# Splitting the 125-row DMA transfers (x tiles, count and bias blocks, outputs) into 112-row and 13-row parts, with the semaphore counts that go with them

A Trainium2 kernel in raw Bass, reviewed for correctness before it was run.

## The reference

~~~python
import numpy as np
import jax
import jax.numpy as jnp
def _softmax(x, axis=-1):
    return jax.nn.softmax(x, axis=axis)
def _gelu(x):
    return jax.nn.gelu(x, approximate=True)
def _silu(x):
    return jax.nn.silu(x)
def _sigmoid(x):
    return jax.nn.sigmoid(x)
def _layernorm(x, axis=-1, eps=1e-05):
    m = jnp.mean(x, axis=axis, keepdims=True)
    v = jnp.var(x, axis=axis, keepdims=True)
    return (x - m) / jnp.sqrt(v + eps)
def _scatter_add(tgt, idx, src, axis=0):
    return tgt.at[idx].add(src)
def _segment_sum(src, seg, n):
    return jax.ops.segment_sum(src, seg, n)
kernel_name = 'mk_gnn_preln_d2_gnn_r8_460af6'
def setup_inputs(seed: int=0):
    np.random.seed(seed)
    _w = jnp.asarray
    def _rec_inputs():
        import jax
        import jax.numpy as jnp
        _gk = jax.random.key(seed)
        x = -0.0002949 + 1 * jax.random.normal(jax.random.fold_in(_gk, 1), (1250, 512), jnp.float32)
        _s = jax.random.randint(jax.random.fold_in(_gk, 2), (10000,), 0, 1250, jnp.int32)
        _d = jax.random.randint(jax.random.fold_in(_gk, 3), (10000,), 0, 1250, jnp.int32)
        _loop = jnp.arange(1250, dtype=jnp.int32)
        src = jnp.concatenate([_s, _d, _loop])
        dst = jnp.concatenate([_d, _s, _loop])
        _o = jnp.argsort(dst, stable=True)
        src = src[_o]
        dst = dst[_o]
        node_vec1 = jax.random.uniform(jax.random.fold_in(_gk, 12), (1250, 1), jnp.float32, 0.0, 0.999957)
        return (x, src, dst, node_vec1)
    x, src, dst, node_vec1 = _rec_inputs()
    def _L0_gnn_setup():
        import jax, jax.numpy as jnp
        import numpy as np
        N_NODES = 40962
        LATENT_DIM = 512
        N_EDGES = 81924
        NUM_BLOCKS = 4
        NUM_HEADS = 4
        NUM_FREQ = 32
        BASE_PERIOD = 16
        NOISE_EMB_DIM = 16
        EPS = 1e-05
        def _cond_layer_norm(x, cond, sw, sb, bw, bb):
            mu = jnp.mean(x, axis=-1, keepdims=True)
            var = jnp.var(x, axis=-1, keepdims=True)
            xn = (x - mu) * jax.lax.rsqrt(var + EPS)
            scale = cond @ sw + sb
            bias = cond @ bw + bb
            return xn * (1.0 + scale) + bias
        def _sparse_attention(x, src, dst, wq, bq, wk, bk, wv, bv, wo, bo):
            N, D = x.shape
            H, Dh = (NUM_HEADS, D // NUM_HEADS)
            q = (x @ wq + bq).reshape(N, H, Dh) * Dh ** (-0.5)
            k = (x @ wk + bk).reshape(N, H, Dh)
            v = (x @ wv + bv).reshape(N, H, Dh)
            scores = jnp.einsum('ehd,ehd->eh', q[src], k[dst])
            smax = jax.ops.segment_max(scores, src, num_segments=N)
            ex = jnp.exp(scores - smax[src])
            denom = jax.ops.segment_sum(ex, src, num_segments=N)
            attn = ex / denom[src]
            out = jax.ops.segment_sum(attn[:, :, None] * v[dst], src, num_segments=N)
            return out.reshape(N, D) @ wo + bo
        def _forward(x, edge_index, noise_levels, f_w1, f_b1, f_w2, f_b2, s1_w, s1_b, b1_w, b1_b, wq, bq, wk, bk, wv, bv, wo, bo, s2_w, s2_b, b2_w, b2_b, m_w1, m_b1, m_w2, m_b2):
            src, dst = (edge_index[0], edge_index[1])
            freqs = jnp.arange(1, NUM_FREQ + 1, dtype=x.dtype) * (2.0 * np.pi / BASE_PERIOD)
            ph = noise_levels * freqs
            emb = jnp.concatenate([jnp.sin(ph), jnp.cos(ph)], axis=-1)
            cond = jax.nn.silu(emb @ f_w1 + f_b1) @ f_w2 + f_b2
            for i in range(NUM_BLOCKS):
                y = _cond_layer_norm(x, cond, s1_w[i], s1_b[i], b1_w[i], b1_b[i])
                y = _sparse_attention(y, src, dst, wq[i], bq[i], wk[i], bk[i], wv[i], bv[i], wo[i], bo[i])
                x = x + y
                y = _cond_layer_norm(x, cond, s2_w[i], s2_b[i], b2_w[i], b2_b[i])
                y = jax.nn.relu(y @ m_w1[i] + m_b1[i]) @ m_w2[i] + m_b2[i]
                x = x + y
            return x
        key = jax.random.key(seed)
        ks = jax.random.split(key, 20)
        def w(k, shape, s=0.02):
            return jax.random.normal(k, shape, dtype=jnp.float32) * s
        D, B, C = (LATENT_DIM, NUM_BLOCKS, NOISE_EMB_DIM)
        z = lambda *s: jnp.zeros(s, jnp.float32)
        return {'latent_mesh_nodes': jax.random.normal(ks[0], (N_NODES, D), dtype=jnp.float32), 'edge_index': jax.random.randint(ks[1], (2, N_EDGES), 0, N_NODES, dtype=jnp.int32), 'noise_levels': jax.random.uniform(ks[2], (N_NODES, 1), dtype=jnp.float32), 'f_w1': w(ks[3], (2 * NUM_FREQ, C)), 'f_b1': z(C), 'f_w2': w(ks[4], (C, C)), 'f_b2': z(C), 's1_w': w(ks[5], (B, C, D)), 's1_b': z(B, D), 'b1_w': w(ks[6], (B, C, D)), 'b1_b': z(B, D), 'wq': w(ks[7], (B, D, D)), 'bq': z(B, D), 'wk': w(ks[8], (B, D, D)), 'bk': z(B, D), 'wv': w(ks[9], (B, D, D)), 'bv': z(B, D), 'wo': w(ks[10], (B, D, D)), 'bo': z(B, D), 's2_w': w(ks[11], (B, C, D)), 's2_b': z(B, D), 'b2_w': w(ks[12], (B, C, D)), 'b2_b': z(B, D), 'm_w1': w(ks[13], (B, D, D)), 'm_b1': z(B, D), 'm_w2': w(ks[14], (B, D, D)), 'm_b2': z(B, D)}
    _L0_gnn_all = _L0_gnn_setup()
    _L0_gnn_in = {k: v for k, v in _L0_gnn_all.items() if k in ('f_w1', 'f_b1', 'f_w2', 'f_b2', 's1_w', 's1_b', 'b1_w', 'b1_b', 'wq', 'bq', 'wk', 'bk', 'wv', 'bv', 'wo', 'bo', 's2_w', 's2_b', 'b2_w', 'b2_b', 'm_w1', 'm_b1', 'm_w2', 'm_b2')}
    del _L0_gnn_all
    def _L1_gnn_setup():
        import jax, jax.numpy as jnp
        import numpy as np
        N, E, D = (6250, 18750, 512)
        def _gcn_conv(x, src, dst, W, b, n):
            h = x @ W
            deg = jax.ops.segment_sum(jnp.ones_like(dst, dtype=x.dtype), dst, num_segments=n)
            dis = jnp.where(deg > 0, jax.lax.rsqrt(jnp.maximum(deg, 1.0)), 0.0)
            norm = dis[src] * dis[dst]
            msg = h[src] * norm[:, None]
            out = jax.ops.segment_sum(msg, dst, num_segments=n)
            return out + b
        key = jax.random.key(seed)
        k = jax.random.split(key, 6)
        x = jax.random.normal(k[0], (N, D), dtype=jnp.float32)
        edge_index = jax.random.randint(k[1], (2, E), 0, N, dtype=jnp.int64)
        s = 1.0 / np.sqrt(D)
        W1 = jax.random.uniform(k[2], (D, D), dtype=jnp.float32, minval=-s, maxval=s)
        b1 = jnp.zeros((D,), dtype=jnp.float32)
        W2 = jax.random.uniform(k[3], (D, D), dtype=jnp.float32, minval=-s, maxval=s)
        b2 = jnp.zeros((D,), dtype=jnp.float32)
        return {'x': x, 'edge_index': edge_index, 'W1': W1, 'b1': b1, 'W2': W2, 'b2': b2}
    _L1_gnn_all = _L1_gnn_setup()
    _L1_gnn_in = {k: v for k, v in _L1_gnn_all.items() if k in ('W1', 'b1', 'W2', 'b2')}
    del _L1_gnn_all
    return {'x': x, 'src': src, 'dst': dst, 'node_vec1': node_vec1, 'L0_gnn_f_w1': _L0_gnn_in['f_w1'], 'L0_gnn_f_b1': _L0_gnn_in['f_b1'], 'L0_gnn_f_w2': _L0_gnn_in['f_w2'], 'L0_gnn_f_b2': _L0_gnn_in['f_b2'], 'L0_gnn_s1_w': _L0_gnn_in['s1_w'], 'L0_gnn_s1_b': _L0_gnn_in['s1_b'], 'L0_gnn_b1_w': _L0_gnn_in['b1_w'], 'L0_gnn_b1_b': _L0_gnn_in['b1_b'], 'L0_gnn_wq': _L0_gnn_in['wq'], 'L0_gnn_bq': _L0_gnn_in['bq'], 'L0_gnn_wk': _L0_gnn_in['wk'], 'L0_gnn_bk': _L0_gnn_in['bk'], 'L0_gnn_wv': _L0_gnn_in['wv'], 'L0_gnn_bv': _L0_gnn_in['bv'], 'L0_gnn_wo': _L0_gnn_in['wo'], 'L0_gnn_bo': _L0_gnn_in['bo'], 'L0_gnn_s2_w': _L0_gnn_in['s2_w'], 'L0_gnn_s2_b': _L0_gnn_in['s2_b'], 'L0_gnn_b2_w': _L0_gnn_in['b2_w'], 'L0_gnn_b2_b': _L0_gnn_in['b2_b'], 'L0_gnn_m_w1': _L0_gnn_in['m_w1'], 'L0_gnn_m_b1': _L0_gnn_in['m_b1'], 'L0_gnn_m_w2': _L0_gnn_in['m_w2'], 'L0_gnn_m_b2': _L0_gnn_in['m_b2'], 'L1_gnn_W1': _L1_gnn_in['W1'], 'L1_gnn_b1': _L1_gnn_in['b1'], 'L1_gnn_W2': _L1_gnn_in['W2'], 'L1_gnn_b2': _L1_gnn_in['b2']}
def reference(x, src, dst, node_vec1, L0_gnn_f_w1, L0_gnn_f_b1, L0_gnn_f_w2, L0_gnn_f_b2, L0_gnn_s1_w, L0_gnn_s1_b, L0_gnn_b1_w, L0_gnn_b1_b, L0_gnn_wq, L0_gnn_bq, L0_gnn_wk, L0_gnn_bk, L0_gnn_wv, L0_gnn_bv, L0_gnn_wo, L0_gnn_bo, L0_gnn_s2_w, L0_gnn_s2_b, L0_gnn_b2_w, L0_gnn_b2_b, L0_gnn_m_w1, L0_gnn_m_b1, L0_gnn_m_w2, L0_gnn_m_b2, L1_gnn_W1, L1_gnn_b1, L1_gnn_W2, L1_gnn_b2):
    import jax
    import jax.numpy as jnp
    def _L0_gnn_ref(latent_mesh_nodes, edge_index, noise_levels, f_w1, f_b1, f_w2, f_b2, s1_w, s1_b, b1_w, b1_b, wq, bq, wk, bk, wv, bv, wo, bo, s2_w, s2_b, b2_w, b2_b, m_w1, m_b1, m_w2, m_b2):
        import jax, jax.numpy as jnp
        import numpy as np
        N_NODES = 40962
        LATENT_DIM = 512
        N_EDGES = 81924
        NUM_BLOCKS = 4
        NUM_HEADS = 4
        NUM_FREQ = 32
        BASE_PERIOD = 16
        NOISE_EMB_DIM = 16
        EPS = 1e-05
        def _cond_layer_norm(x, cond, sw, sb, bw, bb):
            mu = jnp.mean(x, axis=-1, keepdims=True)
            var = jnp.var(x, axis=-1, keepdims=True)
            xn = (x - mu) * jax.lax.rsqrt(var + EPS)
            scale = cond @ sw + sb
            bias = cond @ bw + bb
            return xn * (1.0 + scale) + bias
        def _sparse_attention(x, src, dst, wq, bq, wk, bk, wv, bv, wo, bo):
            N, D = x.shape
            H, Dh = (NUM_HEADS, D // NUM_HEADS)
            q = (x @ wq + bq).reshape(N, H, Dh) * Dh ** (-0.5)
            k = (x @ wk + bk).reshape(N, H, Dh)
            v = (x @ wv + bv).reshape(N, H, Dh)
            scores = jnp.einsum('ehd,ehd->eh', q[src], k[dst])
            smax = jax.ops.segment_max(scores, src, num_segments=N)
            ex = jnp.exp(scores - smax[src])
            denom = jax.ops.segment_sum(ex, src, num_segments=N)
            attn = ex / denom[src]
            out = jax.ops.segment_sum(attn[:, :, None] * v[dst], src, num_segments=N)
            return out.reshape(N, D) @ wo + bo
        def _forward(x, edge_index, noise_levels, f_w1, f_b1, f_w2, f_b2, s1_w, s1_b, b1_w, b1_b, wq, bq, wk, bk, wv, bv, wo, bo, s2_w, s2_b, b2_w, b2_b, m_w1, m_b1, m_w2, m_b2):
            src, dst = (edge_index[0], edge_index[1])
            freqs = jnp.arange(1, NUM_FREQ + 1, dtype=x.dtype) * (2.0 * np.pi / BASE_PERIOD)
            ph = noise_levels * freqs
            emb = jnp.concatenate([jnp.sin(ph), jnp.cos(ph)], axis=-1)
            cond = jax.nn.silu(emb @ f_w1 + f_b1) @ f_w2 + f_b2
            for i in range(NUM_BLOCKS):
                y = _cond_layer_norm(x, cond, s1_w[i], s1_b[i], b1_w[i], b1_b[i])
                y = _sparse_attention(y, src, dst, wq[i], bq[i], wk[i], bk[i], wv[i], bv[i], wo[i], bo[i])
                x = x + y
                y = _cond_layer_norm(x, cond, s2_w[i], s2_b[i], b2_w[i], b2_b[i])
                y = jax.nn.relu(y @ m_w1[i] + m_b1[i]) @ m_w2[i] + m_b2[i]
                x = x + y
            return x
        return _forward(latent_mesh_nodes, edge_index, noise_levels, f_w1, f_b1, f_w2, f_b2, s1_w, s1_b, b1_w, b1_b, wq, bq, wk, bk, wv, bv, wo, bo, s2_w, s2_b, b2_w, b2_b, m_w1, m_b1, m_w2, m_b2)
    def _L1_gnn_ref(x, edge_index, W1, b1, W2, b2):
        import jax, jax.numpy as jnp
        import numpy as np
        N, E, D = (6250, 18750, 512)
        def _gcn_conv(x, src, dst, W, b, n):
            h = x @ W
            deg = jax.ops.segment_sum(jnp.ones_like(dst, dtype=x.dtype), dst, num_segments=n)
            dis = jnp.where(deg > 0, jax.lax.rsqrt(jnp.maximum(deg, 1.0)), 0.0)
            norm = dis[src] * dis[dst]
            msg = h[src] * norm[:, None]
            out = jax.ops.segment_sum(msg, dst, num_segments=n)
            return out + b
        n = x.shape[0]
        loops = jnp.arange(n, dtype=edge_index.dtype)
        src = jnp.concatenate([edge_index[0], loops])
        dst = jnp.concatenate([edge_index[1], loops])
        h = _gcn_conv(x, src, dst, W1, b1, n)
        h = jax.nn.relu(h)
        return _gcn_conv(h, src, dst, W2, b2, n)
    edge_index = jnp.stack([src, dst])
    h = jnp.maximum(_layernorm(x, axis=-1), 0.0)
    x = x + _L0_gnn_ref(h, edge_index, node_vec1, L0_gnn_f_w1, L0_gnn_f_b1, L0_gnn_f_w2, L0_gnn_f_b2, L0_gnn_s1_w, L0_gnn_s1_b, L0_gnn_b1_w, L0_gnn_b1_b, L0_gnn_wq, L0_gnn_bq, L0_gnn_wk, L0_gnn_bk, L0_gnn_wv, L0_gnn_bv, L0_gnn_wo, L0_gnn_bo, L0_gnn_s2_w, L0_gnn_s2_b, L0_gnn_b2_w, L0_gnn_b2_b, L0_gnn_m_w1, L0_gnn_m_b1, L0_gnn_m_w2, L0_gnn_m_b2)
    h = jnp.maximum(_layernorm(x, axis=-1), 0.0)
    x = x + _L1_gnn_ref(h, edge_index, L1_gnn_W1, L1_gnn_b1, L1_gnn_W2, L1_gnn_b2)
    return x
_drawn_inputs = setup_inputs
def setup_inputs(seed=0):
    import zlib
    import numpy as np
    out = dict(_drawn_inputs(seed))
    spreads = {'L0_gnn_f_b1': (0.0, 0.8),
     'L0_gnn_f_b2': (0.0, 0.8),
     'L0_gnn_s1_b': (0.0, 0.744),
     'L0_gnn_b1_b': (0.0, 0.289),
     'L0_gnn_bq': (0.0, 0.8),
     'L0_gnn_bk': (0.0, 0.8),
     'L0_gnn_bv': (0.0, 0.1),
     'L0_gnn_bo': (0.0, 0.1),
     'L0_gnn_s2_b': (0.0, 0.45),
     'L0_gnn_b2_b': (0.0, 0.432),
     'L0_gnn_m_b1': (0.0, 0.1),
     'L0_gnn_m_b2': (0.0, 0.1),
     'L1_gnn_b1': (0.0, 0.341),
     'L1_gnn_b2': (0.0, 0.1)}
    factors = {'node_vec1': 8.0,
     'L0_gnn_f_w1': 8.0,
     'L0_gnn_f_w2': 8.0,
     'L0_gnn_s1_w': 8.0,
     'L0_gnn_b1_w': 8.0,
     'L0_gnn_wq': 4.653,
     'L0_gnn_wk': 4.522,
     'L0_gnn_s2_w': 8.0,
     'L0_gnn_b2_w': 8.0}
    for name, (base, spread) in spreads.items():
        noise = np.random.default_rng([zlib.crc32(name.encode()), seed]).standard_normal(out[name].shape)
        drawn = base * np.exp(spread * noise) if base else spread * noise
        out[name] = jnp.asarray(drawn.astype(out[name].dtype))
    for name, factor in factors.items():
        out[name] = (out[name] * factor).astype(out[name].dtype)
    return out
~~~

## The kernel before

This version passed the check below.

Parts that the change does not touch are left out, as marked.

~~~python
from contextlib import ExitStack
import concourse.bass as bass
from concourse import mybir
ALU = mybir.AluOpType
ACT = mybir.ActivationFunctionType
F32 = mybir.dt.float32
F32R = mybir.dt.float32r
F16 = mybir.dt.float16
BF16 = mybir.dt.bfloat16
I32 = mybir.dt.int32
AX_X = mybir.AxisListType.X
N = 1250
D = 512
E = 21250
L = 4
H = 4
DH = D // H
C = 16
NFREQ = 32
T = 125
NT = N // T
W = 2 * T
NC = NT // 2
KD = D // 128
EC = E // T
QUAD = 4
ECP = EC + QUAD
KC = 96
UNITS = 2 * H
EPS = 1e-5
SCALE = DH ** -0.5
BIG = 1e38
FLOOR = 1e30
MAGIC = 1.5 * 2.0 ** 23
COLS = [(0, 512), (512, 1024), (1024, N)]
PIECES = [(0, 4), (4, 8), (8, NT)]
AHEAD = 2
AHEAD_OF = "sb y yT yTp zC v_e ct ct_t ct_e bst_out bmask bdone ttr Te zB k_e Tp cnt_out q_st qg wa vt".split()
LOW_ROWS = 112
def build(nc, x, src, dst, node_vec1, f_w1, f_b1, f_w2, f_b2, s1_w, s1_b, b1_w, b1_b, wq, bq, wk, bk, wv, bv,
          wo, bo, s2_w, s2_b, b2_w, b2_b, m_w1, m_b1, m_w2, m_b2, g_W1, g_b1, g_W2, g_b2, out):
    counts_dram = nc.dram_tensor("counts_scratch", [N, N], F32, kind="Internal").ap()
    q_dram = nc.dram_tensor("q_scratch", [NC, 128, KD * W], F32, kind="Internal").ap()
    bias_dram = nc.dram_tensor("edge_bias_scratch", [N, N], F32, kind="Internal").ap()
    with ExitStack() as ctx:
# ... lines 46 to 58 left out
        def sem(name):
            return ctx.enter_context(nc.semaphore(name))
# ... lines 61 to 63 left out
        V = place("V", [T, 2, NT, D], F32R, r_kv + 2 * 4 * KD * N)
        pbuf = sb("pbuf", [T, 2 * N])
        P = pbuf[:, :].rearrange("p (b n) -> p b n", b=2)
# ... lines 67 to 69 left out
        PT = place("PT", [T, 2, 2, NT, W], F32R, r_pt)
        wa = place("wa", [128, 3, 2, KD, D], F32R, r_pt)
        WV, WK, WQ = (wa[:, i] for i in range(3))
# ... lines 73 to 76 left out
        WO = wm[:, 0]
# ... lines 78 to 125 left out
        late = packer(r_kv, kv_end)
        counts = late("counts", [T, NT, N])
        disb = late("disb", [128, N])
        aggT = late("aggT", [128, KD, N])
# ... lines 130 to 133 left out
        diags = late2("diags", [T, N])
        xs = late2("xs", [T, 2, D])
        early = packer(r_kv, kv_end - (4 * N + 24))
        early2 = packer(r_bt, r_bt + 2 * 4 * N)
# ... lines 138 to 150 left out
        condT = early("condT", [C + 1, N])
        cblk = place("cblk", [T, NT, T], F32, kv_end - (4 * N + 24))
        early4 = packer(r_wm, r_wm + 4 * 3 * KD * D)
        blk_max = early4("blk_max", [T, NT, T])
        blk_mask = early4("blk_mask", [T, NT, T])
        blk_ln = early4("blk_ln", [T, NT, T])
        blk_bias = early4("blk_bias", [T, NT, T])
        ct = pbuf[:, 0:N]
        early3 = packer(r_qg, r_qg + 2 * 4 * KD * W)
# ... lines 160 to 176 left out
        tab0 = early("tab0", [1, NT], I32)
        ps = ctx.enter_context(nc.psum_tensor("ps", [128, 8, 512], F32))
        psf = ps[:, :, :].rearrange("p b n -> p (b n)")
        ps_S = psf[0:T, 0:N]
        ps_sb = ps[0:T, 0:4, :].rearrange("p (u a) n -> p u a n", u=2)
        ps_T = ps[:, 3:6, :]
        ps_yT = ps[:, 4:6, :]
        ps_q = ps[:, 6:8, :]
        s = {}
        for name in ("x_ld edge_ld small_ld brow_ld ident consts edge_f edge_t edgeT brow_t cols emb_u emb_r emb_f emb emb_h "
                     "h1 cond_mm condT rm rel cand cand_t red red_t tab prefix tabi onehot oh_used ct_mm ct ct_t ct_e "
                     "i_st bmax bln bmask bdone bst_out cnt_out condS0 condS lnhi lnS onesr "
                     "bn stats lnv r0 nw xn sb ysc y yTp yT condc condc_used "
                     "ldA ldLN ldO ldM q_mm q_e k_mm k_e v_mm v_e "
                     "zb zm S ttr exp dmx rden P Tp Te PV oT wo_mm zB st0 st1 qg qgh q_st q_ld khi vt vhi Thi wa_hi wa wm_hi wmS yThi hhi hraw ldG "
                     "h_mm h_e o_mm zC "
                     "g_cnt g_x g_xz g_A g_dg g_diag g_bc g_disb g_hs_mm g_hs g_ag g_agd g_agT g_ft g_fin g_fz g_out z0 settled").split():
            s[name] = sem(name)
        block = ctx.enter_context(nc.Block())
        def rows(ap2):
            return ((0, LOW_ROWS), (LOW_ROWS, T))
        def settled(eng):
            eng.sem_inc(s["settled"], 1)
        @block.sync
        def _(sp):
            sp.dma_start(edge_i[0:128, 0, :], src[0:128 * T].rearrange("(j p) -> j p", p=T)).then_inc(s["edge_ld"], 16)
            sp.dma_start(edge_i[0:EC - 128, 1, :], src[128 * T:E].rearrange("(j p) -> j p", p=T)).then_inc(s["edge_ld"], 16)
            sp.dma_start(edge_i[0:128, 2, :], dst[0:128 * T].rearrange("(j p) -> j p", p=T)).then_inc(s["edge_ld"], 16)
            sp.dma_start(edge_i[0:EC - 128, 3, :], dst[128 * T:E].rearrange("(j p) -> j p", p=T)).then_inc(s["edge_ld"], 16)
            sp.dma_start(nb[:, :], node_vec1.rearrange("n a -> a n").to_broadcast([2 * NFREQ, N])).then_inc(s["small_ld"], 16)
            sp.dma_start(fw1[:, :], f_w1).then_inc(s["small_ld"], 16)
            sp.dma_start(fw2[:, :], f_w2).then_inc(s["small_ld"], 16)
            sp.dma_start(fb[:, 0:1], f_b1.rearrange("(c a) -> c a", a=1)).then_inc(s["small_ld"], 16)
            sp.dma_start(fb[:, 1:2], f_b2.rearrange("(c a) -> c a", a=1)).then_inc(s["small_ld"], 16)
            for i, b in enumerate((bq, bk, m_b1)):
                sp.dma_start(brow[i * L * KD:(i + 1) * L * KD, :], b.rearrange("l (k p) -> (l k) p", p=128)).then_inc(s["brow_ld"], 16)
            sp.dma_start(brow[3 * L * KD:3 * L * KD + KD, :], g_b1.rearrange("(k p) -> k p", p=128)).then_inc(s["brow_ld"], 16)
            for t in range(NT):
                sp.dma_start(z[:, t, :], x[t * T:(t + 1) * T, :]).then_inc(s["x_ld"], 16)
            def load_w(slot, w, name):
                sp.dma_start(slot, w.rearrange("(k p) n -> p k n", p=128)).then_inc(s[name], 16)
            def lay(w, l):
                return w[bass.ds(l, 1)].rearrange("a k n -> (a k) n") if not isinstance(l, int) else w[l]
            def row(b, l):
                return b[bass.ds(l, 1), :] if not isinstance(l, int) else b[l:l + 1, :]
            def load_attn(l, to):
                load_w(to[:, 0], lay(wv, l), "ldA")
                load_w(to[:, 1], lay(wk, l), "ldA")
                load_w(to[:, 2], lay(wq, l), "ldA")
                sp.dma_start(bvb[:, :], row(bv, l).to_broadcast([T, D])).then_inc(s["ldA"], 16)
            def load_ln(l, sw, sbias, bw, bbias):
                for q in (0, 32, 64):
                    sp.dma_start(lnw[q:q + C, 0, :], lay(sw, l)).then_inc(s["ldLN"], 16)
                    sp.dma_start(lnw[q + C:q + C + 1, 0, :], row(sbias, l)).then_inc(s["ldLN"], 16)
                    sp.dma_start(lnw[q:q + C, 1, :], lay(bw, l)).then_inc(s["ldLN"], 16)
                    sp.dma_start(lnw[q + C:q + C + 1, 1, :], row(bbias, l)).then_inc(s["ldLN"], 16)
            def load_o(l):
                load_w(WO, lay(wo, l), "ldO")
                sp.dma_start(bob[:, :], row(bo, l).to_broadcast([T, D])).then_inc(s["ldO"], 16)
            def load_m(l):
                load_w(wm[:, 1], lay(m_w1, l), "ldM")
                load_w(wm[:, 2], lay(m_w2, l), "ldM")
                sp.dma_start(b2b[:, :], row(m_b2, l).to_broadcast([T, D])).then_inc(s["ldM"], 16)
            def load_bias(g, u):
                for a, b in ((0, LOW_ROWS), (LOW_ROWS, T)):
                    start = g * W + u * T + a
                    view = bias_dram[bass.ds(start, b - a), :] if not isinstance(g, int) else bias_dram[start:start + b - a, :]
                    sp.dma_start(bt[a:b, u, :], view).then_inc(s[f"st{u}"], 16)
            def q_view(c):
                return q_dram[c] if isinstance(c, int) else q_dram[bass.ds(c, 1)].rearrange("a p n -> (a p) n")
            qc_flat = qc[:, :, :].rearrange("p k n -> p (k n)")
            load_attn(0, wm)
            sp.wait_ge(s["consts"], 14)
            load_ln(0, s1_w, s1_b, b1_w, b1_b)
            by_tile = [d.rearrange("(a p) m -> p a m", p=T) for d in (counts_dram, bias_dram)]
            with sp.Fori(0, NT) as t:
                sp.wait_ge(s["ct_e"], AHEAD + 3 * (t + 1))
                sp.dma_start(by_tile[0][:, :, bass.ds(t * T, T)], cblk[:, :, :]).then_inc(s["cnt_out"], 16)
                sp.wait_ge(s["bdone"], AHEAD + t + 1)
                sp.dma_start(by_tile[1][:, :, bass.ds(t * T, T)], blk_bias[:, :, :]).then_inc(s["bst_out"], 16)
            sp.wait_ge(s["bst_out"], AHEAD + 16 * NT)
            load_o(0)
            load_m(0)
            def load_x(c):
                for u in range(2):
                    sp.dma_start(xs[:, u, :], x[(2 * c + u) * T:(2 * c + u + 1) * T, :]).then_inc(s["g_x"], 16)
            def layer(l, last):
                with sp.Fori(0, NC) as c:
                    sp.wait_ge(s["q_e"], KD * (l * NC + c + 1))
                    sp.dma_start(q_view(c), qc_flat).then_inc(s["q_st"], 16)
                sp.wait_ge(s["q_mm"], KD * NC * (l + 1))
                settled(sp)
                for u in range(2):
                    load_bias(0, u)
                sp.wait_ge(s["q_st"], AHEAD + 16 * NC * (l + 1))
                settled(sp)
                sp.dma_start(qc_flat, q_view(0)).then_inc(s["q_ld"], 16)
                sp.wait_ge(s["lnS"], 2 * l + 1)
                settled(sp)
                load_ln(l, s2_w, s2_b, b2_w, b2_b)
                with sp.Fori(0, NC - 1) as g:
                    G = l * NC + g
                    sp.wait_ge(s["qg"], AHEAD + H * (G + 1))
                    sp.dma_start(qc_flat, q_view(g + 1)).then_inc(s["q_ld"], 16)
                    for u in range(2):
                        sp.wait_ge(s["ttr"], AHEAD + (UNITS * G + UNITS - 1 + u))
                        load_bias(g + 1, u)
                sp.wait_ge(s["lnS"], 2 * l + 2)
                settled(sp)
                if not last:
                    load_ln(l + 1, s1_w, s1_b, b1_w, b1_b)
                sp.wait_ge(s["PV"], H * NC * (l + 1))
                settled(sp)
                if not last:
                    load_attn(l + 1, wa_raw)
                else:
                    load_w(wa_raw[:, 0], g_W1, "ldA")
                    sp.dma_start(bvb[:, :], g_b2.rearrange("(a n) -> a n", a=1).to_broadcast([T, D])).then_inc(s["ldA"], 16)
                    load_x(0)
                sp.wait_ge(s["zB"], AHEAD + (2 * NC * (l + 1)))
                settled(sp)
                if not last:
                    load_o(l + 1)
                sp.wait_ge(s["zC"], AHEAD + (2 * NC * (l + 1)))
                if not last:
                    load_m(l + 1)
                else:
                    sp.wait_ge(s["wa"], AHEAD + 3 * L + 1)
                    load_w(W2[:, :, :], g_W2, "ldG")
            with sp.Fori(0, L - 1) as l:
                layer(l, False)
            layer(L - 1, True)
            for c in range(1, NC):
                sp.wait_ge(s["g_xz"], c)
                load_x(c)
            sp.wait_ge(s["cnt_out"], AHEAD + 16 * NT)
            for t in range(NT):
                sp.dma_start(counts[:, t, :], counts_dram[t * T:(t + 1) * T, :]).then_inc(s["g_cnt"], 16)
            for t in range(NT):
                sp.wait_ge(s["g_fz"], t + 1)
                sp.dma_start(out[t * T:(t + 1) * T, :], z[:, t, :]).then_inc(s["g_out"], 16)
            sp.wait_ge(s["g_out"], 16 * NT)
        @block.gpsimd
        def _(pool):
            g = nc.gpsimd
            for name in AHEAD_OF:
                pool.sem_inc(s[name], AHEAD)
            g.memset(ident[:, :], 0.0).then_inc(s["ident"], 1)
            pool.wait_ge(s["ident"], 1)
            g.affine_select(out=ident[:, :], in_=ident[:, :], compare_op=ALU.not_equal, fill=1.0, base=0,
                            pattern=[[-1, 128]], channel_multiplier=1).then_inc(s["ident"], 1)
            g.iota(iota_i[:, :], pattern=[[1, N]], base=0, channel_multiplier=0).then_inc(s["consts"], 1)
            pool.wait_ge(s["consts"], 1)
            g.iota(low_i[:, 0:NT], pattern=[[T, NT]], base=0, channel_multiplier=0).then_inc(s["consts"], 1)
            pool.wait_ge(s["consts"], 2)
            g.iota(low_i[:, NT:NT + 1], pattern=[[0, 1]], base=0, channel_multiplier=1).then_inc(s["consts"], 1)
            pool.wait_ge(s["consts"], 3)
            g.iota(freq_i[0:NFREQ, :], pattern=[[0, 1]], base=1, channel_multiplier=1).then_inc(s["consts"], 1)
            pool.wait_ge(s["consts"], 4)
            g.iota(freq_i[NFREQ:2 * NFREQ, :], pattern=[[0, 1]], base=1, channel_multiplier=1).then_inc(s["consts"], 1)
            pool.wait_ge(s["consts"], 5)
            g.memset(offs[0:NFREQ, :], 0.0).then_inc(s["consts"], 1)
            pool.wait_ge(s["consts"], 6)
            g.memset(offs[NFREQ:2 * NFREQ, :], 0.25).then_inc(s["consts"], 1)
            pool.wait_ge(s["consts"], 7)
            g.memset(zeros16[:, :], 0.0).then_inc(s["consts"], 1)
            pool.wait_ge(s["consts"], 8)
# ... lines 344 to 383 left out
            def cond_chunk(f, c):
                pool.wait_ge(s["sb"], AHEAD + f)
                settled(pool)
                g.tensor_copy(condc[:, :], condS[:, bass.ds(c * W, W)].bitcast(F32)).then_inc(s["condc"], 1)
            pool.wait_ge(s["condS"], 1)
            split_ln(0)
            cond_chunk(0, 0)
            with pool.Fori(0, NT) as t:
                pool.wait_ge(s["ct_e"], AHEAD + 3 * (t + 1))
                settled(pool)
                g.tensor_scalar(blk_max[:, :, :], cblk[:, :, :], 1.0, None, ALU.max).then_inc(s["bmax"], 1)
                pool.wait_ge(s["bdone"], AHEAD + t)
                settled(pool)
                g.tensor_scalar(blk_mask[:, :, :], cblk[:, :, :], 0.0, -BIG, ALU.is_equal, ALU.mult).then_inc(s["bmask"], 1)
                pool.wait_ge(s["bmask"], AHEAD + t + 1)
                pool.wait_ge(s["bln"], t + 1)
                pool.wait_ge(s["bst_out"], AHEAD + t * 16)
                settled(pool)
                g.tensor_tensor(blk_bias[:, :, :], blk_mask[:, :, :], blk_ln[:, :, :], ALU.add).then_inc(s["bdone"], 1)
            def q_head(G, h):
                pool.wait_ge(s["q_ld"], 16 * (G + 1))
# ... lines 405 to 409 left out
            def v_split(l, c):
                for u in range(2):
                    i = 2 * (l * NC + c) + u
                    pool.wait_ge(s["vt"], AHEAD + i + 1)
                    settled(pool)
                    vh = V[:, 0, bass.ds(2 * c + u, 1), :].rearrange("p a d -> p (a d)")
                    vl = V[:, 1, bass.ds(2 * c + u, 1), :].rearrange("p a d -> p (a d)")
                    g.tensor_copy(vh, ztmp[:, u, :]).then_inc(s["vhi"], 1)
                    pool.wait_ge(s["vhi"], i + 1)
# ... lines 419 to 436 left out
            def layer(l, last):
# ... lines 438 to 441 left out
                settled(pool)
                q_head(l * NC, 0)
                v_split(l, NC - 1)
                for h in range(1, H):
                    q_head(l * NC, h)
                attn_bias(l)
                with pool.Fori(0, NC - 1) as g_:
                    G = l * NC + g_
                    for h in range(H):
                        pool.wait_ge(s["S"], UNITS * G + 2 * h + 2)
                        q_head(G + 1, h)
                split_ln(2 * l + 1)
                cond_chunk(2 * NC * l + NC, 0)
                mlp_bias(l, 0)
                for c in range(NC):
                    if c + 1 < NC:
                        cond_chunk(2 * NC * l + NC + c + 1, c + 1)
                    h_low(l, c)
                    if c + 1 < NC:
                        mlp_bias(l, c + 1)
                    if 0 < c < 4 and not (last and c > 1):
                        split_wa(wa_raw, l + 1, c - 1, 32 if last else 64, KD)
                if not last:
                    split_ln(2 * l + 2)
                    cond_chunk(2 * NC * (l + 1), 0)
            pool.wait_ge(s["cnt_out"], AHEAD + 16 * NT)
            with pool.Fori(0, L - 1) as l:
                layer(l, False)
            layer(L - 1, True)
            pool.wait_ge(s["zC"], AHEAD + 2 * NC * L)
            g.memset(ones[:, :], 1.0).then_inc(s["onesr"], 1)
        @block.scalar
        def _(act):
            sc = nc.scalar
            act.wait_ge(s["consts"], 14)
            act.wait_ge(s["emb_f"], 1)
            sc.activation(embT[:, :], phr[:, :], ACT.Sin, scale=6.2831850).then_inc(s["emb"], 1)
            act.wait_ge(s["emb_h"], 3)
            act.wait_ge(s["small_ld"], 16 * 5)
            sc.activation(h1T[:, :], psf[0:C, 0:N], ACT.Silu, bias=fb[:, 0:1]).then_inc(s["h1"], 1)
            sc.preload_act_table_set("natural_log_exp_and_others")
            for i, (a, b) in enumerate(COLS):
                act.wait_ge(s["cond_mm"], 3)
                sc.activation(condT[0:C, a:b], psf[0:C, 2048 + a:2048 + b], ACT.Identity, bias=fb[:, 1:2]).then_inc(s["condT"], 1)
            act.wait_ge(s["i_st"], 2)
            sc.activation(dis_a[:, :], mv_all[:, :, 1], ACT.Ln, bias=eps[:, :]).then_inc(s["i_st"], 1)
            act.wait_ge(s["i_st"], 3)
            sc.activation(dis0[:, :], dis_a[:, :], ACT.Exp, scale=-0.5).then_inc(s["i_st"], 1)
            act.wait_ge(s["i_st"], 9)
            for t in range(NT):
                sc.activation(z[:, t, :], z[:, t, :], ACT.Relu, bias=dis_b[:, t:t + 1], scale=dis[:, t:t + 1]).then_inc(s["z0"], 1)
            with act.Fori(0, NT) as t:
                act.wait_ge(s["ct_mm"], t + 1)
                act.wait_ge(s["ct_t"], AHEAD + 3 * t)
                sc.activation(ct, ps_S, ACT.Copy, accum_out=deg[:, bass.ds(t, 1)]).then_inc(s["ct"], 1)
                act.wait_ge(s["cnt_out"], AHEAD + 16 * t)
                act.wait_ge(s["bmask"], AHEAD + t)
                for p, (a, b) in enumerate(PIECES):
                    act.wait_ge(s["ct_t"], AHEAD + (t * 3 + p + 1))
                    sc.activation(cblk[:, a:b, :], ps_T[0:T, p, 0:(b - a) * T].rearrange("p (t n) -> p t n", n=T),
                                  ACT.Copy).then_inc(s["ct_e"], 1)
                act.wait_ge(s["bmax"], t + 1)
                sc.activation(blk_ln[:, :, :], blk_max[:, :, :], ACT.Ln).then_inc(s["bln"], 1)
            def rsqrt0(f):
                act.wait_ge(s["stats"], f + 1)
                sc.activation(lnv[:, :], mv[:, :, 1], ACT.Ln, bias=eps[:, :]).then_inc(s["lnv"], 1)
                act.wait_ge(s["lnv"], f + 1)
                sc.activation(r0[:, :], lnv[:, :], ACT.Exp, scale=-0.5).then_inc(s["r0"], 1)
            def yT_out(f):
                for a in range(2):
                    act.wait_ge(s["yTp"], AHEAD + 2 * f + a + 1)
                    sc.activation(yT[:, 0, 2 * a:2 * a + 2].rearrange("p k n -> p (k n)"), ps_yT[:, a, 0:2 * W],
                                  ACT.Copy).then_inc(s["yThi"], 1)
            def q_out(l, c):
                act.wait_ge(s["q_st"], AHEAD + 16 * (l * NC + c))
                act.wait_ge(s["qg"], AHEAD + H * NC * l)
                for j in range(KD):
                    act.wait_ge(s["q_mm"], KD * (l * NC + c) + (j | 1) + 1)
                    sc.activation(qc[:, j, :], ps_q[:, j // 2, (j % 2) * W:(j % 2 + 1) * W], ACT.Identity,
                                  bias=cols[:, bass.ds(l * KD + j, 1)], scale=SCALE).then_inc(s["q_e"], 1)
            def k_out(l, c):
                for j in range(KD):
                    act.wait_ge(s["k_mm"], KD * (l * NC + c) + (j | 1) + 1)
                    sc.activation(kT[:, 0, j, bass.ds(c * W, W)], ps_yT[:, j // 2, (j % 2) * W:(j % 2 + 1) * W], ACT.Identity,
                                  bias=cols[:, bass.ds(l * KD + (L * KD + j), 1)]).then_inc(s["khi"], 1)
            def h_out(l, c):
                for j in range(KD):
                    act.wait_ge(s["h_mm"], KD * (l * NC + c) + (j | 1) + 1)
                    for o, name in ((hT[:, 0, j, :], "hhi"), (qc[:, j, :], "hraw")):
                        sc.activation(o, ps_q[:, j // 2, (j % 2) * W:(j % 2 + 1) * W], ACT.Relu,
                                      bias=cols[:, bass.ds(2 * L * KD + l * KD + j, 1)]).then_inc(s[name], 1)
            def split_m(l):
                act.wait_ge(s["ldM"], 48 * (l + 1))
# ... lines 535 to 607 left out
        def _(dve):
# ... lines 609 to 654 left out
            n_tab = [0]
            def tab_step(ins):
                n_tab[0] += 1
                ins.then_inc(s["tab"], 1)
                dve.wait_ge(s["tab"], n_tab[0])
            R = [rtab[:, i * NT:(i + 1) * NT] for i in range(6)]
            tab_step(v.tensor_copy(rtab[:, 0:2 * NT], ps[0:1, 5, 256:256 + 2 * NT]))
            tab_step(v.tensor_tensor(R[3], R[0], R[1], ALU.add))
            tab_step(v.tensor_scalar(R[4], R[3], float(-ECP), 1.0, ALU.add, ALU.max))
            tab_step(v.tensor_scalar(R[2], R[0], -1.0, float(ECP), ALU.mult, ALU.add))
            tab_step(v.tensor_scalar(tab[:, 0:NT], R[2], float(ECP - QUAD), None, ALU.min))
            tab_step(v.tensor_scalar(tab0[:, :], R[4], float(QUAD - 1), None, ALU.add))
            tab_step(v.tensor_scalar(tab[:, NT:2 * NT], tab0[:, :], QUAD.bit_length() - 1, None, ALU.arith_shift_right))
            tab_step(v.tensor_copy(R[5], tab[:, NT:2 * NT]))
            tab_step(v.memset(rtab[:, 0:1], 0.0))
            for t in range(1, NT):
                tab_step(v.tensor_tensor(rtab[:, t:t + 1], rtab[:, t - 1:t], R[5][:, t - 1:t], ALU.add))
            v.tensor_copy(tab[:, 2 * NT:3 * NT], R[0]).then_inc(s["tabi"], 1)
            dve.wait_ge(s["tabi"], 1)
            dve.wait_ge(s["edgeT"], 1)
            dve.wait_ge(s["condT"], 3)
            v.tensor_copy(condS[0:C + 1, :], condT[:, :])
            v.tensor_copy(condS[32:32 + C + 1, :], condT[:, :]).then_inc(s["condS0"], 1)
            dve.wait_ge(s["condS0"], 1)
            v.tensor_tensor(condS[64:64 + C + 1, :], condT[:, :], condS[0:C + 1, :].bitcast(F32), ALU.subtract).then_inc(s["condS"], 1)
            dve.wait_ge(s["x_ld"], 16 * NT)
            for t in range(NT):
                e = v.bn_stats(stats_all[:, t, :], z[:, t, :])
            e.then_inc(s["i_st"], 1)
            dve.wait_ge(s["i_st"], 1)
            for t in range(NT):
                e = v.bn_aggr(mv_all[:, t, :], stats_all[:, t, :])
            e.then_inc(s["i_st"], 1)
            dve.wait_ge(s["i_st"], 4)
            v.scalar_tensor_tensor(out=dis_a[:, :], in0=mv_all[:, :, 1], scalar=EPS, in1=dis0[:, :], op0=ALU.add,
                                   op1=ALU.mult).then_inc(s["i_st"], 1)
            dve.wait_ge(s["i_st"], 5)
            v.tensor_tensor(dis_b[:, :], dis_a[:, :], dis0[:, :], ALU.mult).then_inc(s["i_st"], 1)
            dve.wait_ge(s["i_st"], 6)
            v.tensor_scalar(dis_a[:, :], dis_b[:, :], -0.5, 1.5, ALU.mult, ALU.add).then_inc(s["i_st"], 1)
            dve.wait_ge(s["i_st"], 7)
            v.tensor_tensor(dis[:, :], dis_a[:, :], dis0[:, :], ALU.mult).then_inc(s["i_st"], 1)
            dve.wait_ge(s["i_st"], 8)
            v.scalar_tensor_tensor(out=dis_b[:, :], in0=mv_all[:, :, 0], scalar=-1.0, in1=dis[:, :], op0=ALU.mult,
                                   op1=ALU.mult).then_inc(s["i_st"], 1)
            with dve.Fori(0, NT) as t:
                first = dve.value_load(tab[0:1, bass.ds(t, 1)], min_val=0, max_val=ECP - QUAD)
                quads = dve.value_load(tab[0:1, bass.ds(t + NT, 1)], min_val=1, max_val=EC // QUAD + 1)
                before = dve.value_load(tab[0:1, bass.ds(t + 2 * NT, 1)], min_val=0, max_val=(EC // QUAD + 1) * NT)
                with dve.Fori(0, quads) as i:
                    used = dve.snap((before + i) * QUAD)
                    chunk0 = dve.snap((first + i * QUAD).with_bounds(min_val=0, max_val=ECP - QUAD))
                    for b in range(QUAD):
                        dve.wait_ge(s["oh_used"], used + (b + 1))
                        v.tensor_scalar(oh_dst[:, b, 0:T], iota16[:, bass.ds(t * T, T)],
                                        edgeT[:, 1, bass.ds(chunk0 + b, 1)], None, ALU.is_equal)
                        v.tensor_scalar(oh_src[:, b, :], iota16[:, :], edgeT[:, 0, bass.ds(chunk0 + b, 1)], None,
                                        ALU.is_equal).then_inc(s["onehot"], 1)
            def front_stats(f, c):
# ... lines 714 to 721 left out
            def tile_of(c, u):
                i = 2 * c + u
                return z[:, i, :] if isinstance(i, int) else z[:, bass.ds(i, 1), :].rearrange("p a d -> p (a d)")
            def front_norm(f, c):
                dve.wait_ge(s["r0"], f + 1)
# ... lines 727 to 760 left out
            def k_out(l, c):
                for j in range(KD):
                    dve.wait_ge(s["khi"], KD * (l * NC + c) + (j | 1) + 1)
                    v.scalar_tensor_tensor(out=kT[:, 1, j, bass.ds(c * W, W)], in0=ps_yT[:, j // 2, (j % 2) * W:(j % 2 + 1) * W],
                                           scalar=cols[:, bass.ds(l * KD + (L * KD + j), 1)],
                                           in1=kT[:, 0, j, bass.ds(c * W, W)].bitcast(F32), op0=ALU.add,
                                           op1=ALU.subtract).then_inc(s["k_e"], 1)
            def v_out(l, c):
# ... lines 769 to 794 left out
            def attn_add(l, g_):
                G = l * NC + g_
# ... lines 797 to 800 left out
            def mlp_add(l, c):
                a = l * NC + c
                for u in range(2):
                    dve.wait_ge(s["zm"], 2 * a + u + 1)
                    dve.wait_ge(s["o_mm"], 2 * a + u + 1)
                    v.tensor_tensor(tile_of(c, u), ps_q[0:T, u, :], tile_of(c, u), ALU.add).then_inc(s["zC"], 1)
                    if u == 0:
                        yT_low(2 * NC * l + NC + c + 1)
            def unit(G, k, last):
                n = k + 2
                if n < UNITS or not last:
                    score_max(G + n // UNITS, UNITS * G + n, n % 2, False)
                turn_low(UNITS * G + k, k // 2, k % 2)
                if n < UNITS or not last:
                    normalise(UNITS * G + n, n % 2)
            def attn_first(l, g_, before):
                for k in range(2):
                    unit(l * NC + g_, k, False)
                if before:
                    attn_add(l, g_ - 1)
            def attn_rest(l, g_, last):
                for k in range(2, UNITS):
                    unit(l * NC + g_, k, last)
            def front_relu(c):
                f = 2 * NC * L + c
                dve.wait_ge(s["g_x"], 32 * (c + 1))
                v.tensor_tensor(z[:, 2 * c:2 * c + 2, :], z[:, 2 * c:2 * c + 2, :], xs[:, :, :], ALU.add).then_inc(s["g_xz"], 1)
                dve.wait_ge(s["g_xz"], c + 1)
                front_stats(f, c)
                front_norm(f, c)
                dve.wait_ge(s["xn"], f + 1)
                dve.wait_ge(s["yTp"], AHEAD + 2 * f)
                v.tensor_scalar(y, xn, 0.0, None, ALU.max).then_inc(s["y"], 1)
            def layer(l, last):
                f = 2 * NC * l
                dve.wait_ge(s["zC"], AHEAD + f)
                settled(dve)
                with dve.Fori(0, NC - 1) as c:
                    front_stats(f + c + 1, c + 1)
                    front_norm(f + c + 1, c + 1)
                    k_out(l, c)
                    front_mod(f + c + 1)
                    v_out(l, c)
                    yT_low(f + c + 1)
                k_out(l, NC - 1)
                v_out(l, NC - 1)
                for u in range(2):
                    score_max(l * NC, UNITS * NC * l + u, u, True)
                for u in range(2):
                    normalise(UNITS * NC * l + u, u)
                attn_first(l, 0, False)
# ... lines 852 to 889 left out
            v.tensor_scalar(dis_b[:, :], deg[:, :], 1.0, None, ALU.add).then_inc(s["g_dg"], 1)
            dve.wait_ge(s["g_dg"], 3)
            v.tensor_tensor(dis_a[:, :], dis_b[:, :], dis0[:, :], ALU.mult).then_inc(s["g_dg"], 1)
            dve.wait_ge(s["g_dg"], 4)
            v.tensor_tensor(dis_a[:, :], dis_a[:, :], dis0[:, :], ALU.mult).then_inc(s["g_dg"], 1)
            dve.wait_ge(s["g_dg"], 5)
            v.tensor_scalar(dis_b[:, :], dis_a[:, :], -0.5, 1.5, ALU.mult, ALU.add).then_inc(s["g_dg"], 1)
            dve.wait_ge(s["g_dg"], 6)
            v.tensor_tensor(dis[:, :], dis_b[:, :], dis0[:, :], ALU.mult).then_inc(s["g_dg"], 1)
            dve.wait_ge(s["g_dg"], 7)
            fg = 2 * NC * L
            dve.wait_ge(s["zC"], AHEAD + fg)
            for c in range(NC):
                if c + 1 < NC:
                    front_relu(c + 1)
                for u in range(2):
                    dve.wait_ge(s["g_hs_mm"], 2 * c + u + 1)
                    v.tensor_scalar(hs[:, 2 * c + u, :], ps_q[0:T, u, :], dis[:, 2 * c + u:2 * c + u + 1], None,
                                    ALU.mult).then_inc(s["g_hs"], 1)
                if c + 1 < NC:
                    yT_low(fg + c + 1)
            dve.wait_ge(s["wa"], AHEAD + 3 * L + 1)
            for t in range(NT):
                e = v.tensor_scalar(diags[:, t * T:(t + 1) * T], ident[0:T, 0:T], dis[:, t:t + 1], None, ALU.mult)
            e.then_inc(s["g_diag"], 1)
            dve.wait_ge(s["g_cnt"], 16 * NT)
            for t in range(NT):
                e = v.tensor_tensor(counts[:, t, t * T:(t + 1) * T], counts[:, t, t * T:(t + 1) * T], ident[0:T, 0:T], ALU.add)
            e.then_inc(s["g_A"], 1)
            dve.wait_ge(s["g_bc"], 1)
            v.tensor_copy(disb[:, :], psf[:, 0:N]).then_inc(s["g_disb"], 1)
            dve.wait_ge(s["g_disb"], 1)
            for j in range(KD):
                dve.wait_ge(s["g_ag"], j + 1)
                o = 1536 * (j % 2)
                v.tensor_tensor(aggT[:, j, :], psf[:, o:o + N], disb[:, :], ALU.mult).then_inc(s["g_agd"], 1)
            for t in range(NT):
                dve.wait_ge(s["g_hs_mm"], NT + t + 1)
                v.tensor_scalar(hs[:, t, :], ps_q[0:T, t % 2, :], dis[:, t:t + 1], None, ALU.mult).then_inc(s["g_hs"], 1)
            for t in range(NT):
                dve.wait_ge(s["g_ft"], t + 1)
                v.scalar_tensor_tensor(out=ztmp[:, t % 2, :], in0=ps[0:T, t % 2, :], scalar=dis[:, t:t + 1], in1=bvb[:, :],
                                       op0=ALU.mult, op1=ALU.add).then_inc(s["g_fin"], 1)
                dve.wait_ge(s["g_fin"], t + 1)
                v.tensor_tensor(z[:, t, :], z[:, t, :], ztmp[:, t % 2, :], ALU.add).then_inc(s["g_fz"], 1)
        @block.tensor
        def _(pe):
            mm = nc.tensor.matmul
            turn = nc.tensor.transpose
            pe.wait_ge(s["ident"], 2)
            pe.wait_ge(s["edge_f"], 1)
# ... lines 941 to 966 left out
            with pe.Fori(0, NT) as t:
                quads = pe.value_load(tab[0:1, bass.ds(t + NT, 1)], min_val=1, max_val=EC // QUAD + 1)
                before = pe.value_load(tab[0:1, bass.ds(t + 2 * NT, 1)], min_val=0, max_val=(EC // QUAD + 1) * NT)
                pe.wait_ge(s["ct"], AHEAD + t)
                for a, b in COLS:
# ... lines 972 to 1155 left out
            for j in range(KD):
# ... lines 1157 to 1159 left out
                for a, b in COLS:
                    for m in range(NT):
                        e = mm(psf[:, o + a:o + b], hs[:, m, j * 128:(j + 1) * 128], counts[:, m, a:b],
                               start=(m == 0), stop=(m == NT - 1))
                e.then_inc(s["g_ag"], 1)
# ... lines 1165 to 1173 left out
            for t in range(NT):
                if t >= 2:
                    pe.wait_ge(s["g_fin"], t - 1)
                for m in range(NT):
                    e = mm(ps[0:T, t % 2, :], counts[:, m, t * T:(t + 1) * T], hs[:, m, :], start=(m == 0), stop=(m == NT - 1))
                e.then_inc(s["g_ft"], 1)
_P = "L0_gnn_"
_INS = ["x", "src", "dst", "node_vec1"] + [_P + n for n in (
    "f_w1 f_b1 f_w2 f_b2 s1_w s1_b b1_w b1_b wq bq wk bk wv bv wo bo s2_w s2_b b2_w b2_b m_w1 m_b1 m_w2 m_b2").split()] + [
    "L1_gnn_W1", "L1_gnn_b1", "L1_gnn_W2", "L1_gnn_b2"]
def kernel(**inputs):
# ... lines 1185 to 1190 left out
    for name in _INS:
        a = _np.ascontiguousarray(inputs[name])
        arrays[f"in_{name}_dram"] = a
        args.append(nc.dram_tensor(f"in_{name}_dram", a.shape, _mybir.dt.from_np(a.dtype), kind="ExternalInput").ap())
    args.append(nc.dram_tensor("out_0_dram", (N, D), F32, kind="ExternalOutput").ap())
# ... lines 1196 to 1199 left out
~~~

## The change

A transfer over T = 125 rows spreads poorly, because the DMA uses the largest engine count up to 16 that divides the slowest dimension, which for 125 is 5. A new helper `move` issues each such copy as rows 0:112 and rows 112:125, so the large part runs on all 16 engines and the remainder on 13. It is applied to the x loads, the count and bias block stores, the counts reload and the output stores. Each copy now adds 32 to its semaphore instead of 16, and the waits are scaled to match.

~~~diff
--- before.py
+++ after.py
@@ -198,8 +198,11 @@
         def settled(eng):
             eng.sem_inc(s["settled"], 1)
         @block.sync
         def _(sp):
+            def move(to, of, name):
+                for a, b in ((0, LOW_ROWS), (LOW_ROWS, T)):
+                    sp.dma_start(to[a:b], of[a:b]).then_inc(s[name], 16)
             sp.dma_start(edge_i[0:128, 0, :], src[0:128 * T].rearrange("(j p) -> j p", p=T)).then_inc(s["edge_ld"], 16)
             sp.dma_start(edge_i[0:EC - 128, 1, :], src[128 * T:E].rearrange("(j p) -> j p", p=T)).then_inc(s["edge_ld"], 16)
             sp.dma_start(edge_i[0:128, 2, :], dst[0:128 * T].rearrange("(j p) -> j p", p=T)).then_inc(s["edge_ld"], 16)
             sp.dma_start(edge_i[0:EC - 128, 3, :], dst[128 * T:E].rearrange("(j p) -> j p", p=T)).then_inc(s["edge_ld"], 16)
@@ -211,9 +214,9 @@
             for i, b in enumerate((bq, bk, m_b1)):
                 sp.dma_start(brow[i * L * KD:(i + 1) * L * KD, :], b.rearrange("l (k p) -> (l k) p", p=128)).then_inc(s["brow_ld"], 16)
             sp.dma_start(brow[3 * L * KD:3 * L * KD + KD, :], g_b1.rearrange("(k p) -> k p", p=128)).then_inc(s["brow_ld"], 16)
             for t in range(NT):
-                sp.dma_start(z[:, t, :], x[t * T:(t + 1) * T, :]).then_inc(s["x_ld"], 16)
+                move(z[:, t, :], x[t * T:(t + 1) * T, :], "x_ld")
             def load_w(slot, w, name):
                 sp.dma_start(slot, w.rearrange("(k p) n -> p k n", p=128)).then_inc(s[name], 16)
             def lay(w, l):
                 return w[bass.ds(l, 1)].rearrange("a k n -> (a k) n") if not isinstance(l, int) else w[l]
@@ -250,17 +253,17 @@
             load_ln(0, s1_w, s1_b, b1_w, b1_b)
             by_tile = [d.rearrange("(a p) m -> p a m", p=T) for d in (counts_dram, bias_dram)]
             with sp.Fori(0, NT) as t:
                 sp.wait_ge(s["ct_e"], AHEAD + 3 * (t + 1))
-                sp.dma_start(by_tile[0][:, :, bass.ds(t * T, T)], cblk[:, :, :]).then_inc(s["cnt_out"], 16)
+                move(by_tile[0][:, :, bass.ds(t * T, T)], cblk, "cnt_out")
                 sp.wait_ge(s["bdone"], AHEAD + t + 1)
-                sp.dma_start(by_tile[1][:, :, bass.ds(t * T, T)], blk_bias[:, :, :]).then_inc(s["bst_out"], 16)
-            sp.wait_ge(s["bst_out"], AHEAD + 16 * NT)
+                move(by_tile[1][:, :, bass.ds(t * T, T)], blk_bias, "bst_out")
+            sp.wait_ge(s["bst_out"], AHEAD + 32 * NT)
             load_o(0)
             load_m(0)
             def load_x(c):
                 for u in range(2):
-                    sp.dma_start(xs[:, u, :], x[(2 * c + u) * T:(2 * c + u + 1) * T, :]).then_inc(s["g_x"], 16)
+                    move(xs[:, u, :], x[(2 * c + u) * T:(2 * c + u + 1) * T, :], "g_x")
             def layer(l, last):
                 with sp.Fori(0, NC) as c:
                     sp.wait_ge(s["q_e"], KD * (l * NC + c + 1))
                     sp.dma_start(q_view(c), qc_flat).then_inc(s["q_st"], 16)
@@ -308,15 +311,15 @@
             layer(L - 1, True)
             for c in range(1, NC):
                 sp.wait_ge(s["g_xz"], c)
                 load_x(c)
-            sp.wait_ge(s["cnt_out"], AHEAD + 16 * NT)
+            sp.wait_ge(s["cnt_out"], AHEAD + 32 * NT)
             for t in range(NT):
-                sp.dma_start(counts[:, t, :], counts_dram[t * T:(t + 1) * T, :]).then_inc(s["g_cnt"], 16)
+                move(counts[:, t, :], counts_dram[t * T:(t + 1) * T, :], "g_cnt")
             for t in range(NT):
                 sp.wait_ge(s["g_fz"], t + 1)
-                sp.dma_start(out[t * T:(t + 1) * T, :], z[:, t, :]).then_inc(s["g_out"], 16)
-            sp.wait_ge(s["g_out"], 16 * NT)
+                move(out[t * T:(t + 1) * T, :], z[:, t, :], "g_out")
+            sp.wait_ge(s["g_out"], 32 * NT)
         @block.gpsimd
         def _(pool):
             g = nc.gpsimd
             for name in AHEAD_OF:
@@ -463,9 +466,9 @@
                         split_wa(wa_raw, l + 1, c - 1, 32 if last else 64, KD)
                 if not last:
                     split_ln(2 * l + 2)
                     cond_chunk(2 * NC * (l + 1), 0)
-            pool.wait_ge(s["cnt_out"], AHEAD + 16 * NT)
+            pool.wait_ge(s["cnt_out"], AHEAD + 32 * NT)
             with pool.Fori(0, L - 1) as l:
                 layer(l, False)
             layer(L - 1, True)
             pool.wait_ge(s["zC"], AHEAD + 2 * NC * L)
@@ -493,9 +496,9 @@
             with act.Fori(0, NT) as t:
                 act.wait_ge(s["ct_mm"], t + 1)
                 act.wait_ge(s["ct_t"], AHEAD + 3 * t)
                 sc.activation(ct, ps_S, ACT.Copy, accum_out=deg[:, bass.ds(t, 1)]).then_inc(s["ct"], 1)
-                act.wait_ge(s["cnt_out"], AHEAD + 16 * t)
+                act.wait_ge(s["cnt_out"], AHEAD + 32 * t)
                 act.wait_ge(s["bmask"], AHEAD + t)
                 for p, (a, b) in enumerate(PIECES):
                     act.wait_ge(s["ct_t"], AHEAD + (t * 3 + p + 1))
                     sc.activation(cblk[:, a:b, :], ps_T[0:T, p, 0:(b - a) * T].rearrange("p (t n) -> p t n", n=T),
@@ -676,9 +679,9 @@
             v.tensor_copy(condS[0:C + 1, :], condT[:, :])
             v.tensor_copy(condS[32:32 + C + 1, :], condT[:, :]).then_inc(s["condS0"], 1)
             dve.wait_ge(s["condS0"], 1)
             v.tensor_tensor(condS[64:64 + C + 1, :], condT[:, :], condS[0:C + 1, :].bitcast(F32), ALU.subtract).then_inc(s["condS"], 1)
-            dve.wait_ge(s["x_ld"], 16 * NT)
+            dve.wait_ge(s["x_ld"], 32 * NT)
             for t in range(NT):
                 e = v.bn_stats(stats_all[:, t, :], z[:, t, :])
             e.then_inc(s["i_st"], 1)
             dve.wait_ge(s["i_st"], 1)
@@ -822,9 +825,9 @@
                 for k in range(2, UNITS):
                     unit(l * NC + g_, k, last)
             def front_relu(c):
                 f = 2 * NC * L + c
-                dve.wait_ge(s["g_x"], 32 * (c + 1))
+                dve.wait_ge(s["g_x"], 64 * (c + 1))
                 v.tensor_tensor(z[:, 2 * c:2 * c + 2, :], z[:, 2 * c:2 * c + 2, :], xs[:, :, :], ALU.add).then_inc(s["g_xz"], 1)
                 dve.wait_ge(s["g_xz"], c + 1)
                 front_stats(f, c)
                 front_norm(f, c)
@@ -911,9 +914,9 @@
             dve.wait_ge(s["wa"], AHEAD + 3 * L + 1)
             for t in range(NT):
                 e = v.tensor_scalar(diags[:, t * T:(t + 1) * T], ident[0:T, 0:T], dis[:, t:t + 1], None, ALU.mult)
             e.then_inc(s["g_diag"], 1)
-            dve.wait_ge(s["g_cnt"], 16 * NT)
+            dve.wait_ge(s["g_cnt"], 32 * NT)
             for t in range(NT):
                 e = v.tensor_tensor(counts[:, t, t * T:(t + 1) * T], counts[:, t, t * T:(t + 1) * T], ident[0:T, 0:T], ALU.add)
             e.then_inc(s["g_A"], 1)
             dve.wait_ge(s["g_bc"], 1)
~~~

## The check

The check is the build for the chip, then a run in the instruction-level simulator with its race detector on. The run must end, and the outputs must be finite and agree with the reference within bounds. The ways it can end:

A. it passes
B. a data race: two accesses to the same memory (SBUF, PSUM or DRAM) that nothing orders, a PSUM bank conflict among them
C. a semaphore race: a wait that different increments can meet, or an increment or clear that is not ordered with a wait and can change what the wait sees
D. deadlock or hang: instructions wait on each other for ever, whether the build finds the cycle, the simulator stops, or the run times out
E. NaN or inf turns up in an output or on the way
F. wrong values: finite, but they differ from the reference by more than the check allows
G. a read of memory that was never written or still holds another tile's data, or an access out of bounds
H. the build refuses the kernel: no space, an operand or instruction that the hardware rules do not allow, or a check of the builder such as low-precision accumulation
I. the chip stops the program with an error

## The review, before the run

**Shapes and slices.** `move` slices dim 0 of both sides at 0:112 and 112:125. For `z[:, t, :]`, `xs[:, u, :]`, `counts[:, t, :]`, `cblk` and `blk_bias`, dim 0 is the 125 partitions. On the DRAM side it is either 125 rows or the `p` of `"(a p) m -> p a m"`. The two parts cover every row once and do not overlap. Slicing a view that already holds `bass.ds(t * T, T)` leaves the dynamic dimension alone. `bt[a:b, u, :]` already uses the same split. No dtype or value changes, so numerics are untouched.

**x_ld.** 10 tiles × 32 = 320. DVE waits `32 * NT` = 320, the full group. Safe.

**g_x.** Each `load_x` makes two moves, so 64. `front_relu` waits `64 * (c + 1)`. The next `load_x(c)` is issued after `g_xz >= c`, so `xs` is free. Safe.

**g_cnt and g_out.** Each totals 320, and both waits are `32 * NT`. Safe.

**cnt_out.** It starts at AHEAD = 2 and gains 32 per trip.
- ACT waits `AHEAD + 32 * t` before rewriting `cblk`, which is exactly all stores of trips 0..t-1. The store of trip t needs ACT's later `ct_e`, so it cannot contribute early.
- SP and Pool wait `AHEAD + 32 * NT`. Safe.

**bst_out.** It is also 2 at the start and now gains 32 per trip through `move(by_tile[1][...], blk_bias, "bst_out")`. SP's final wait is `AHEAD + 32 * NT`, which is right. Pool's block loop also waits on it, and no hunk touches that line: `pool.wait_ge(s["bst_out"], AHEAD + t * 16)`. This wait guards the next write, `g.tensor_tensor(blk_bias[:, :, :], blk_mask..., blk_ln..., ALU.add)`, against the previous trip's store still reading `blk_bias`.

Trip by trip:
- t = 0 waits for 2, met by the initial increment. Nothing is in flight.
- t = 1 waits for 18. Trip 0 issued two stores of +16 each (2 → 18 → 34). Either one alone meets the wait while the other may still be reading its rows of `blk_bias`.
- t = 2 waits for 34, but all stores of trips 0 and 1 reach 66. Trip 0's pair meets it alone, and so would one half from each trip.
- t = 9 waits for 146, where 290 is needed.

**Whether something else orders the two.** Pool's `ct_e` wait in trip t implies that ACT saw `cnt_out >= 2 + 32t`, so the count stores of trip t-1 landed. The bias store of trip t-1 is issued after those, once `bdone` has risen, so they say nothing about it. `bdone`, `bmask` and `bln` come from Pool and ACT and do not depend on that store. SP starts the next trip without waiting for it. The DMA page of the Trainium skill says that DMAs from one issuing engine do not complete in order. It also says that two in flight on one semaphore can fill each other's count. Issue order on SP therefore does not help.

In simulated time the stores probably finish long before Pool returns, because a trip includes a long matmul loop. The values would then come out right. The detector judges ordering rather than luck.

**Which report comes first.** The trip-1 wait can be met by either of two unordered increments, which is a semaphore race at the wait itself. The write that follows also conflicts with the unfinished read, which is a data race on `blk_bias`. The wait executes first. If the detector instead treats stores from one queue as ordered, only the data race remains. The visible code waits for whole DMA groups (`x_ld`, `g_cnt`) where per-tile waits would be natural, which suggests partial-group waits are not accepted.

**Deadlock.** The stale target is too low, so it cannot block. Every raised target equals an attainable total.

**Least trust:** Pool's wait on `bst_out` in the block loop.

A 5%, B 35%, C 56%, D 1%, E 0.5%, F 0.5%, G 0.5%, H 1%, I 0.5%

Forecast: C

## The result

The version failed with a semaphore race.

~~~text
SemaphoreRace: Pool (I-707) waits for semaphore $139 bst_out >= 18, which can be met by SP (I-215) (incremented it to 18) and also by SP (I-216) (incremented it to 34): on hardware the wait may pass after either.
~~~

## The repair

A later version passed the same check. Against the failing version:

~~~diff
--- before.py
+++ after.py
@@ -394,19 +394,19 @@
             with pool.Fori(0, NT) as t:
                 pool.wait_ge(s["ct_e"], AHEAD + 3 * (t + 1))
                 settled(pool)
                 g.tensor_scalar(blk_max[:, :, :], cblk[:, :, :], 1.0, None, ALU.max).then_inc(s["bmax"], 1)
                 pool.wait_ge(s["bdone"], AHEAD + t)
                 settled(pool)
                 g.tensor_scalar(blk_mask[:, :, :], cblk[:, :, :], 0.0, -BIG, ALU.is_equal, ALU.mult).then_inc(s["bmask"], 1)
                 pool.wait_ge(s["bmask"], AHEAD + t + 1)
                 pool.wait_ge(s["bln"], t + 1)
-                pool.wait_ge(s["bst_out"], AHEAD + t * 16)
+                pool.wait_ge(s["bst_out"], AHEAD + t * 32)
                 settled(pool)
                 g.tensor_tensor(blk_bias[:, :, :], blk_mask[:, :, :], blk_ln[:, :, :], ALU.add).then_inc(s["bdone"], 1)
             def q_head(G, h):
                 pool.wait_ge(s["q_ld"], 16 * (G + 1))
                 settled(pool)
                 g.tensor_copy(qg[:, 0, h, :], qc[:, h, :]).then_inc(s["qgh"], 1)
                 pool.wait_ge(s["qgh"], H * G + h + 1)
                 settled(pool)
                 g.tensor_tensor(qg[:, 1, h, :], qc[:, h, :], qg[:, 0, h, :].bitcast(F32), ALU.subtract).then_inc(s["qg"], 1)
~~~

## Why

**The fault.** The helper `move` issues one copy as two DMAs, rows 0:112 and 112:125. Each ends in `.then_inc(s[name], 16)`. In the block loop on SP, `move(by_tile[1][:, :, bass.ds(t * T, T)], blk_bias, "bst_out")` replaced a single store. `bst_out` therefore gains 32 per trip where it used to gain 16.

In the printed code two waits depend on that semaphore. SP's wait after the loop was raised to `AHEAD + 32 * NT`. Pool's wait inside its own block loop was left as `pool.wait_ge(s["bst_out"], AHEAD + t * 16)`. It guards `g.tensor_tensor(blk_bias[:, :, :], blk_mask[:, :, :], blk_ln[:, :, :], ALU.add)`, which overwrites the buffer that the previous trip's stores read.

**How the message arises.** `bst_out` is listed in `AHEAD_OF`, so it starts at `AHEAD` = 2.

- In trip 0 Pool waits for 2, which already holds. Pool writes `blk_bias` and raises `bdone`.
- SP then issues trip 0's two stores. Their completions take the semaphore from 2 to 18 and from 18 to 34.
- In trip 1 Pool waits for 2 + 16 = 18. That is the "bst_out >= 18" of the report.

The two increments named, "incremented it to 18" and "incremented it to 34", must be trip 0's pair. Trip 1's stores wait for `bdone` to reach `AHEAD + 2`, and Pool raises it there only after the wait in question.

Nothing orders the two stores' completions, so which of them brings the count to 18 is open. The wait does not establish that both have finished. Later trips are also short: trip 2 waits for 34 where 66 is needed, and trip 9 waits for 146 where 290 is needed.

Before the change the rule was exact. There was one store of 16 per trip, so `AHEAD + t * 16` meant that all earlier stores had landed.

**The repair.** The only changed line makes the wait `AHEAD + t * 32`. Trip 1 now needs 34, which takes both of trip 0's increments. In general, trip t needs 2 + 32t, the starting 2 plus everything issued in trips 0 to t-1. Trip t's own stores cannot contribute early, because they wait for the `bdone` that Pool raises after this wait.

This is a cure and does more than quiet the checker: the write to `blk_bias` now follows the completion of every store that reads the old contents. It gives up nothing of the split into 112 and 13 rows.

**Not involved.** The targets of `x_ld`, `g_x`, `g_cnt`, `g_out` and `cnt_out`, and SP's final wait on `bst_out`, were all scaled with their increments. The repair leaves them as they were, and the later version passes with them.

**Not settled.** The run stopped on the semaphore race. It does not show whether the detector would also have reported a data race on `blk_bias`, or whether any value would have come out wrong. The evidence gives no timing for the stores against Pool's next write.

## On a chip

By the Trainium skill's DMA page, DMAs from one issuing engine need not complete in order, and two in flight on one semaphore can fill each other's count, so Pool could overwrite `blk_bias` while part of the earlier store is still reading it, and wrong edge biases could reach `bias_dram`. The hazard is therefore real on a chip. How often the timing would let it do harm is not shown, since some of the next trip's work lies between the stores and the next write.

## The review in hindsight

The review found the fault and chose the right letter. The step that decided it was listing every wait on each semaphore whose increment had doubled, and noting of Pool's `bst_out` wait that "no hunk touches that line". It then counted trip 1 as "2 → 18 → 34" against a target of 18, which are the numbers in the report.

It also closed the escape routes before settling: `ct_e`, `cnt_out` and `bdone` say nothing about the bias store, and issue order on SP does not order completions.

Two points were weaker. "Either one alone meets the wait" is not the whole hazard at trip 1, which the review touches only in its later remark that two DMAs can "fill each other's count". The cited page has each DMA's count arrive in steps from several engines, so a mixture of both stores' partial counts can also reach 16. The choice of C over B also leaned partly on a guess from the grouped waits on `x_ld` and `g_cnt`. The firmer ground was the one it gave first: the ambiguous wait executes before the write that conflicts.

## What to carry to other kernels

When one DMA becomes two on the same semaphore, search for every wait on that semaphore on every engine, including waits that protect a buffer from being overwritten, and rescale each one. For each wait, write the initial value plus the sum of all increments that can be issued before it passes, and compare that with the target for trips 0, 1 and the last. A wait whose target is left too low does not itself block, so the run may go on with the guard gone.
